# Graph network: mean edge aggregation, then max-stabilised attention over edge windows

A Trainium2 kernel in raw Bass, and a series of changes to it. Each change is traced through the code, then its result is given.

The kernel walks the edges in groups of `P * J` = 1664 and scatters each group into a `W`-wide window of destination nodes, using one-hot matrices and TensorE matmuls. A first phase adds edge features and counts into `sums_norms`, and a chunked node phase then forms means, a softplus update, normalised features and the projected queries in `QK`. An attention phase gathers source rows by indirect DMA and computes scores in PSUM. It keeps a running maximum per node in `top`, rescales the earlier sums and adds the weighted rows, and a last phase projects the sums and writes the output. The five engines run separate programs in one block and are ordered only by counting semaphores. Several SBUF buffers (`work`, `rows`, `onehot`) and PSUM pairs (`pA` to `pD`) are reused from phase to phase.

## The inputs

The reference program's inputs, by name, type and shape:

~~~text
x: float32 [6250, 128]
src: int32 [206250]
dst: int32 [206250]
edge_attr_128: float32 [206250, 128]
L0_gnn_global_feats: float32 [256, 64]
L0_gnn_W: float32 [128, 320]
L1_gnn_Wq: float32 [128, 128]
L1_gnn_Wk: float32 [128, 128]
L1_gnn_Wv: float32 [128, 128]
L1_gnn_Wp: float32 [128, 128]
L1_gnn_bp: float32 [128]
~~~

## The kernel

This version passes the check below. Parts that the changes do not touch are left out, as marked.

~~~python
from contextlib import ExitStack
import concourse.bass as bass
from concourse import mybir
F32 = mybir.dt.float32
BF16 = mybir.dt.bfloat16
I32 = mybir.dt.int32
ALU = mybir.AluOpType
ACT = mybir.ActivationFunctionType
AX = mybir.AxisListType
P = 128
J = 13
GROUP = P * J
W = 56
WS = 64
NT = 125
CT = 5
PAIR = 2
NODE_START = 6
POOL_TILES = 11
RING = 4
BIG = 1.0e30
CLIP = 1.9287498479639178e-22
LN_EPS = 1e-5
LN2 = 0.6931471805599453
def build(nc, x, src, dst, edge_attr, global_feats, W0, Wq, Wk, Wv, Wp, bp, out):
    N, D = x.shape
    E = src.shape[0]
    GF = global_feats.shape[1]
    assert D == P and N % (NT * CT) == 0
    G = -(-E // GROUP)
    LAST = E - GROUP
    REPEATED = (G - 1) * GROUP - LAST
    assert G % RING == 0 and G % 2 == 0 and 0 <= REPEATED < GROUP and G <= P
    TILES = N // NT
    CHUNKS = TILES // CT
    CN = CT * NT
    NW = -(-N // W)
    PAIRS = TILES // PAIR
    assert TILES % PAIR == 0 and NODE_START + PAIRS <= G // RING
    FIRST = 512
    NPAD = N + W
    SCALE = float(D) ** -0.5
    x_t = x.rearrange("(t p) d -> p t d", p=NT)
    out_t = out.rearrange("(t p) d -> p t d", p=NT)
    def group_edges(g):
        return edge_attr[bass.ds(g * GROUP, GROUP), :].rearrange("(p j) d -> p j d", j=J)
    def group_sources(g):
        return src[bass.ds(g * GROUP, GROUP)].rearrange("(p j) -> p j", j=J)
    with ExitStack() as ctx:
        def sb(name, shape, dt=F32):
            return ctx.enter_context(nc.sbuf_tensor(name, shape, dt))
        def ps(name, shape, dt=F32):
            return ctx.enter_context(nc.psum_tensor(name, shape, dt))
        def sem(name):
            return ctx.enter_context(nc.semaphore(name))
        h_table = nc.dram_tensor("h_table", [N, D], F32, kind="Internal").ap()
# ... lines 57 to 83 left out
        X = sb("X", [NT, TILES, D])
        sums_norms = sb("sums_norms", [P, 2, NPAD])
        acc = sums_norms[:, 0, :]
        norm = sums_norms[:, 1, :]
        top = sb("top", [P, NPAD])
        QK = sb("QK", [P, NPAD])
        dst_i = QK[:, 0:G * J].bitcast(I32)
# ... lines 91 to 98 left out
        onehot16 = [work[:, 3 * J * D + i * J * W // 2:3 * J * D + (i + 1) * J * W // 2].bitcast(BF16)
                    .rearrange("p (j n) -> p j n", n=W) for i in range(RING)]
        def upper(t):
            return t.bitcast(BF16)[:, :, 1:2 * D:2]
        rowsT = work[:, 0:J * P].rearrange("p (j e) -> p j e", e=P)
        unmask, masked, centred, probs = (
            work[:, J * P + i * J * W:J * P + (i + 1) * J * W].rearrange("p (j n) -> p j n", n=W)
            for i in range(4))
        onehot = sb("onehot", [P, 2, J, W])
        tile_top = sb("tile_top", [P, W])
        group_top = sb("group_top", [W, 1])
        prob_sum = sb("prob_sum", [P, W])
        new_top = sb("new_top", [P, W])
        drop = sb("drop", [P, W])
        inverse = sb("inverse", [NT, 2, CT])
        rescale = sb("rescale", [P, 2, W])
        sum1, negmean1, squares1, var1, rstd1, newton1, shift1 = (
            sb(f"ln1_{what}", [NT, TILES]) for what in
            ("sum", "negmean", "squares", "var", "rstd", "newton", "shift"))
# ... lines 118 to 120 left out
        def chunk_buffer(slot, half, parts=P):
            return rows[0:parts, slot].rearrange("p j d -> p (j d)")[:, half * 6 * D:half * 6 * D + CT * D]\
                .rearrange("p (t d) -> p t d", d=D)
        def flat(chunk):
            return chunk.rearrange("p t d -> p (t d)")[:, 0:CN]
        def by_tile(flat_chunk):
            return flat_chunk.rearrange("p (t n) -> p t n", n=NT)
# ... lines 128 to 134 left out
        inverse_count = flat(chunk_buffer(3, 1))
        correction = work[:, 0:CN]
        spare = onehot[:, :, :, :].rearrange("p s j n -> p (s j n)")
        h1 = spare[0:NT, 0:PAIR * D].rearrange("p (t d) -> p t d", d=D)
        h1T = spare[:, PAIR * D:PAIR * D + PAIR * NT]
        unused = spare[0:NT, 3 * PAIR * D:(3 * PAIR + CT) * D].rearrange("p (t d) -> p t d", d=D)
        agg_sumT = [rows[:, i].rearrange("p j d -> p (j d)")[:, 0:2 * CN].rearrange("p (s n) -> p s n", n=CN)
                    for i in range(2)]
        h_in = [chunk_buffer(2, 0, NT), chunk_buffer(2, 1, NT)]
        y = [chunk_buffer(3, 0, NT), chunk_buffer(3, 1, NT)]
        pA = ps("pA", [P, 2, 512])
        pB = ps("pB", [P, 2, 512])
        pC = ps("pC", [P, 2, 512])
        pD = ps("pD", [P, 2, 512])
        def two_banks(t):
            return t[:, :, :].rearrange("p b n -> p (b n)")
        def node_tiles(t, width=P):
            return two_banks(t)[:, 0:CT * P].rearrange("p (t d) -> p t d", d=P)[:, :, 0:width]
        scores_ps = [two_banks(t)[:, 0:J * WS].rearrange("p (j n) -> p j n", n=WS)[:, :, 0:W] for t in (pB, pC)]
        turned_ps = pD[0:W, 0, 0:P]
        spread_ps = pD[:, 0, P:P + W]
        agg_ps = pD[:, 1, 0:W]
        dst_loaded = sem("dst_loaded")
        x_loaded = sem("x_loaded")
        weights_loaded = sem("weights_loaded")
        edges_loaded = [sem(f"edges_loaded{i}") for i in range(RING)]
        const_made = sem("const_made")
        zeroed = sem("zeroed")
        weight_turned = sem("weight_turned")
# ... lines 164 to 195 left out
        inverse_used = sem("inverse_used")
        mean_turn = sem("mean_turn")
        correction_step = sem("correction_step")
        mean_ready = sem("mean_ready")
# ... lines 200 to 211 left out
        h2T_ready = sem("h2T_ready")
        qk_ready = sem("qk_ready")
        qk_stored = sem("qk_stored")
        cleared = sem("cleared")
        qk_padded = sem("qk_padded")
        srcs_loaded = [sem(f"srcs_loaded{i}") for i in range(RING)]
        gather_turn = sem("gather_turn")
        gathered = [sem(f"gathered{i}") for i in range(RING)]
        rows_turned = sem("rows_turned")
        rowsT_ready = sem("rowsT_ready")
        scores_ready = sem("scores_ready")
        hot_ready = sem("hot_ready")
        unmask_ready = sem("unmask_ready")
        masked_ready = sem("masked_ready")
        tile_top_ready = sem("tile_top_ready")
        top_turn = sem("top_turn")
        top_turned = sem("top_turned")
        group_top_ready = sem("group_top_ready")
        top_spread = sem("top_spread")
        new_top_ready = sem("new_top_ready")
        drop_ready = sem("drop_ready")
        rescale_ready = sem("rescale_ready")
        top_stored = sem("top_stored")
        centred_ready = sem("centred_ready")
        exp_ready = sem("exp_ready")
# ... lines 237 to 254 left out
        GATHER = 16 * J
        WIDE = G
        def wait_if(eng, s, value):
            if not isinstance(value, int) or value > 0:
                eng.wait_ge(s, value)
        def over_tiles(row, n=W):
            return row.unsqueeze(1).to_broadcast([P, J, n])
        def over_window(cols):
            return cols.unsqueeze(2).to_broadcast([P, J, W])
        def load_base(eng, g):
            return eng.value_load(base_i[0:1, bass.ds(g, 1)], min_val=0, max_val=N - 1)
        def load_wide(eng):
            return eng.value_load(wide_i[0:1, 0:1], min_val=0, max_val=1)
        block = ctx.enter_context(nc.Block())
        @block.sync
        def _(sp):
# ... lines 271 to 279 left out
            def load_edges(source, slot, free):
                wait_if(sp, sums_ready, free)
                sp.dma_start(rows[:, slot], source).then_inc(edges_loaded[slot], 16)
# ... lines 283 to 300 left out
            def load_sources(source, slot, engine_done):
                for s, value in engine_done:
                    wait_if(sp, s, value)
                sp.dma_start(srcs[:, slot], source).then_inc(srcs_loaded[slot], 16)
# ... lines 305 to 317 left out
            def load_h(c, slot):
                sp.dma_start(h_in[slot], h_table_t[:, bass.ds(c * CT, CT), :]).then_inc(h_in_loaded[slot], 16)
            def store_y(c, slot):
                sp.wait_ge(y_ready, c + 1)
                sp.dma_start(out_t[:, bass.ds(c * CT, CT), :], y[slot]).then_inc(out_stored[slot], 16)
            sp.wait_ge(all_added, 1)
            load_h(0, 0)
            load_h(1, 1)
            with sp.Fori(0, CHUNKS // 2 - 1) as k:
                for i in range(2):
                    store_y(k * 2 + i, i)
                    load_h(k * 2 + i + 2, i)
            for i in range(2):
                store_y(CHUNKS - 2 + i, i)
            for i in range(2):
                sp.wait_ge(out_stored[i], 16 * (CHUNKS // 2))
        @block.gpsimd
        def _(pool):
            pool.memset(ident[:, :], 0.0).then_inc(const_made, 1)
            pool.memset(ones[:, :], 1.0).then_inc(const_made, 1)
            pool.memset(ones16[:, :], 1.0).then_inc(const_made, 1)
            pool.iota(window_iota[:, :], pattern=[[1, W]], base=0, channel_multiplier=0,
                      allow_small_or_imprecise_dtypes=True).then_inc(const_made, 1)
            pool.wait_ge(const_made, 4)
            pool.affine_select(out=ident[:, :], in_=ident[:, :], compare_op=ALU.not_equal, fill=1.0, base=0,
                               pattern=[[-1, P]], channel_multiplier=1).then_inc(const_made, 1)
            pool.memset(sums_norms[:, :, :], 0.0).then_inc(zeroed, 1)
            pool.wait_ge(prep, 3)
            pool.affine_select(out=dst_f[:, (G - 1) * J:G * J], in_=dst_f[:, (G - 1) * J:G * J],
                               compare_op=ALU.is_ge, fill=-1.0, base=-REPEATED, pattern=[[1, J]],
                               channel_multiplier=J).then_inc(repeated_masked, 1)
            pool.memset(QK[:, N:NPAD], 0.0).then_inc(qk_padded, 1)
            def split_lowest(slot, m, used):
                pool.wait_ge(residue_ready, m + 1)
                wait_if(pool, sums_ready, used)
                pool.tensor_tensor(lowest[slot][:, 0:POOL_TILES], residue[slot][:, 0:POOL_TILES],
                                   upper(residue[slot])[:, 0:POOL_TILES], ALU.subtract) \
                    .then_inc(lowest_ready, 1)
# ... lines 356 to 365 left out
            def mean_features(c):
                pool.wait_ge(inverse_ready, c + 1)
                wait_if(pool, mean_ready, c)
                pool.sem_inc(mean_turn, 1)
                pool.tensor_tensor(correction, norm[:, bass.ds(c * CN, CN)], inverse_count, ALU.mult) \
                    .then_inc(correction_step, 1)
                pool.tensor_tensor(part_mean, acc[:, bass.ds(c * CN, CN)], inverse_count, ALU.mult) \
                    .then_inc(inverse_used, 1)
                pool.wait_ge(correction_step, c * 2 + 1)
                pool.sem_inc(mean_turn, 1)
                pool.tensor_scalar(correction, correction, -1.0, 2.0, ALU.mult, ALU.add) \
                    .then_inc(correction_step, 1)
                pool.wait_ge(correction_step, c * 2 + 2)
                pool.wait_ge(inverse_used, c + 1)
                wait_if(pool, update_mm, c)
                pool.tensor_tensor(meanT, part_mean, correction, ALU.mult).then_inc(mean_ready, 1)
            mean_features(0)
            with pool.Fori(1, CHUNKS) as c:
                mean_features(c)
            pool.wait_ge(update_ready, CHUNKS)
            pool.memset(top[:, :], -BIG).then_inc(cleared, 1)
            pool.memset(sums_norms[:, :, :], 0.0).then_inc(cleared, 1)
            last_row = pool.to_reg(N - 1)
            def gather(slot, loads, free):
                pool.wait_ge(srcs_loaded[slot], loads)
                wait_if(pool, agg_ready, free)
                pool.sem_inc(gather_turn, 1)
                for j in range(J):
                    pool.indirect_dma_start(
                        out=rows[:, slot, j, :], out_offset=None, in_=h_table,
                        in_offset=bass.IndirectOffsetOnAxis(ap=srcs[:, slot, j:j + 1], axis=0),
                        bounds_check=last_row).then_inc(gathered[slot], 16)
            pool.wait_ge(h2_stored, 16 * CHUNKS)
            pool.wait_ge(x1_ready, CHUNKS)
            gather(0, 16, 0)
            gather(1, 16, 0)
            pool.wait_ge(qk_ready, CHUNKS)
            gather(2, 16, 0)
            gather(3, 16, 0)
            with pool.Fori(1, G // RING) as k:
                for i in range(RING):
                    gather(i, (k + 1) * 16, k * RING + (i - RING + 1))
            with pool.If(wide > 0):
                with pool.Fori(0, G) as g:
                    gather(0, (g + G // RING + 1) * 16, WIDE + g * NW)
            def add_bias(slot, c, loads):
                pool.wait_ge(h_in_loaded[slot], loads)
                pool.tensor_tensor(h_in[slot], h_in[slot], bp_rep[:, :].unsqueeze(1).to_broadcast([NT, CT, P]),
                                   ALU.add).then_inc(bias_added, 1)
            for i in range(2):
                add_bias(i, i, 16)
            with pool.Fori(1, CHUNKS // 2) as k:
                for i in range(2):
                    add_bias(i, k * 2 + i, (k + 1) * 16)
        @block.tensor
        def _(pe):
            pe.wait_ge(const_made, 5)
            pe.wait_ge(weights_loaded, 16 * 7)
            pe.transpose(pA[:, 0, 0:P], W0_sb[:, 0:D], ident[:, :])
            pe.transpose(pA[:, 0, P:2 * P], W0_sb[:, D:2 * D], ident[:, :])
            pe.transpose(pA[0:GF, 0, 2 * P:3 * P], W0_sb[:, 2 * D:2 * D + GF], ident[:, :])
            pe.transpose(pA[:, 0, 3 * P:4 * P], Wp_sb[:, :], ident[:, :]).then_inc(weight_turned, 1)
            pe.matmul(pA[:, 1, 0:P], Wq_sb[:, :], Wk_sb[:, :], start=True, stop=True).then_inc(weight_turned, 1)
            pe.wait_ge(weight_copied, 4)
            pe.matmul(pB[:, 0, 0:P], Wv_sb[:, :], WpT[:, :], start=True, stop=True)
            pe.matmul(pB[:, 0, P:P + 1], WgT[:, :], g0[:, :], start=True, stop=True).then_inc(weight_turned, 1)
            pe.wait_ge(prep, 3)
            pe.transpose(pD[0:G, 0, 0:P], low_p[:, :], ident[:, :])
            pe.transpose(pD[0:G, 0, P:2 * P], high_p[:, :], ident[:, :]).then_inc(bounds_turned, 1)
            pe.wait_ge(prep, 6)
            pe.matmul(pD[:, 1, 0:G], ones[0:G, :], low_diag[:, :], start=True, stop=True).then_inc(bounds_turned, 1)
            pe.transpose(pD[0:1, 1, P:P + G], high[:, :], ident[0:G, 0:G]).then_inc(bounds_turned, 1)
            def sums(slot, edge_slot, hot, loads, n, m, lag):
                pe.wait_ge(edges_loaded[edge_slot], loads)
# ... lines 440 to 455 left out
            def turn_h1(p):
                pe.wait_ge(h1_ready, p + 1)
                wait_if(pe, h1T_ready, p)
                for t in range(PAIR):
                    mm = pe.transpose(pC[:, 0, t * P:t * P + NT], h1[:, t, :], ident[0:NT, 0:NT])
                mm.then_inc(h1_turned, 1)
            def project_nodes(p):
                pe.wait_ge(h1T_ready, p + 1)
                wait_if(pe, node_part_stored, p)
                pe.matmul(pD[:, 0, 0:PAIR * NT], WnT[:, :], h1T, start=True, stop=True) \
                    .then_inc(node_part_ready, 1)
            def edge_round(k, pair=None):
                for i in range(RING):
                    sums(i % 2, i, onehot16[i], (k + 1) * 16, k * RING + i, k * RING + i, 2)
                    if pair is not None and i == 0:
                        turn_h1(pair)
                    if pair is not None and i == 2:
                        project_nodes(pair)
# ... lines 474 to 488 left out
            def project_mean(c):
                pe.wait_ge(mean_ready, c + 1)
                wait_if(pe, update_ready, c)
                pe.matmul(pB[:, 0, 0:FIRST], WeT[:, :], meanT[:, 0:FIRST], start=True, stop=True)
                pe.matmul(pB[:, 1, 0:CN - FIRST], WeT[:, :], meanT[:, FIRST:CN],
                          start=True, stop=True).then_inc(update_mm, 1)
            def turn_update(c):
                pe.wait_ge(softp_summed, c + 1)
                wait_if(pe, x1_ready, c)
                for t in range(CT):
                    mm = pe.transpose(node_tiles(pA)[0:NT, t, :], by_tile(softp)[:, t, :], ident[:, :])
                mm.then_inc(softp_turned, 1)
            def query(c):
# ... lines 502 to 509 left out
                pe.matmul(pD[:, 1, 0:CN - FIRST], Wqk[:, :], h2T[:, FIRST:CN],
                          start=True, stop=True).then_inc(qk_ready, 1)
            pe.wait_ge(sums_added, G)
            pe.wait_ge(node_part_stored, PAIRS)
# ... lines 514 to 518 left out
            query(0)
            with pe.Fori(2, CHUNKS - 1) as c:
                turn_update(c)
                project_mean(c + 1)
                query(c - 1)
            turn_update(CHUNKS - 1)
            query(CHUNKS - 2)
            query(CHUNKS - 1)
            pe.wait_ge(qk_stored, CHUNKS)
            pe.wait_ge(qk_padded, 1)
            TURNS = [range(0, 4), range(4, 7), range(7, 10), range(10, 13)]
            def turn_rows(rows_slot, gathers, m, turns):
                if turns[0] == 0:
                    pe.wait_ge(gathered[rows_slot], gathers)
                for q in turns:
                    wait_if(pe, rowsT_ready, m * 4 + q - 1)
                    for a, j in enumerate(TURNS[q]):
                        mm = pe.transpose(pA[:, q % 2, a * P:(a + 1) * P], rows[:, rows_slot, j, :], ident[:, :])
                    mm.then_inc(rows_turned, 1)
            def scores(slot, base, n, m, lag):
                pe.wait_ge(rowsT_ready, m * 4 + 4)
                wait_if(pe, masked_ready, n - lag + 1)
                for j in range(J):
                    mm = pe.matmul(scores_ps[slot][:, j, :], rowsT[:, j, :], QK[:, bass.ds(base, W)],
                                   start=True, stop=True)
                mm.then_inc(scores_ready, 1)
            def turn_top(n):
                pe.wait_ge(tile_top_ready, n + 1)
                wait_if(pe, new_top_ready, n)
                pe.sem_inc(top_turn, 1)
                pe.transpose(turned_ps, tile_top[:, :], ident[:, :]).then_inc(top_turned, 1)
            def spread_top(n):
                pe.wait_ge(const_made, 5)
                pe.wait_ge(group_top_ready, n + 1)
                pe.transpose(spread_ps, group_top[:, :].to_broadcast([W, P]), ident[0:W, 0:W]) \
                    .then_inc(top_spread, 1)
            def aggregate(rows_slot, n, tiles):
                if tiles[0] == 0:
                    pe.wait_ge(probs_ready, n + 1)
                    wait_if(pe, agg_added, n)
                for j in tiles:
                    mm = pe.matmul(agg_ps, rows[:, rows_slot, j, :], probs[:, j, :],
                                   start=(j == 0), stop=(j == J - 1))
                if tiles[-1] == J - 1:
                    mm.then_inc(agg_ready, 1)
            ALL, EARLY, LATE = range(J), range(0, 6), range(6, J)
            def edge_step(i, g, next_gathers, first=False, last=False):
                scores(i % 2, load_base(pe, g), g, g, 2)
                if not last:
                    turn_rows((i + 1) % RING, next_gathers, g + 1, (0, 1))
                if not first:
                    aggregate((i - 1) % RING, g - 1, EARLY)
                if not last:
                    turn_rows((i + 1) % RING, next_gathers, g + 1, (2, 3))
                turn_top(g)
                if not first:
                    aggregate((i - 1) % RING, g - 1, LATE)
                spread_top(g)
            turn_rows(0, GATHER, 0, (0, 1, 2, 3))
            for g in range(RING):
                edge_step(g, g, (2 if g == RING - 1 else 1) * GATHER, first=(g == 0))
            with pe.Fori(1, G // RING - 1) as k:
                for i in range(RING):
                    edge_step(i, k * RING + i, (k + (2 if i == RING - 1 else 1)) * GATHER)
            for i in range(RING):
                edge_step(i, G - RING + i, G // RING * GATHER, last=(i == RING - 1))
# ... lines 585 to 594 left out
            def project_aggregate(i, c):
                pe.wait_ge(aggT_ready, c + 1)
                wait_if(pe, y_step, (c - 1) * CT)
                for t in range(CT):
                    mm = pe.matmul(pD[0:NT, i, t:t + 1], by_tile(agg_sumT[i][:, 1, :])[:, t, :], ones[:, 0:1],
                                   start=True, stop=True)
                mm.then_inc(sum_mm, 1)
# ... lines 602 to 605 left out
            for i in range(2):
                project_aggregate(i, i)
            with pe.Fori(1, CHUNKS // 2) as k:
                for i in range(2):
                    project_aggregate(i, k * 2 + i)
        @block.scalar
        def _(act):
            def root(v, r, turn):
                act.wait_ge(var_ready, turn)
                act.activation(r[:, :], v[:, :], ACT.Ln).then_inc(log_ready, 1)
                act.wait_ge(log_ready, turn)
                act.activation(r[:, :], r[:, :], ACT.Exp, scale=-0.5).then_inc(root_ready, 1)
            act.preload_act_table_set("natural_log_exp_and_others")
            act.wait_ge(x_loaded, 16)
            def tile_sums(c):
                if not isinstance(c, int):
                    act.wait_ge(tile_sums_ready, c * CT)
                    act.sem_inc(sums_turn, 1)
                for t in range(CT):
                    act.activation(unused[:, t, :], X[:, bass.ds(c * CT + t, 1), :].squeeze(1), ACT.Copy,
                                   accum_out=sum1[:, bass.ds(c * CT + t, 1)]).then_inc(tile_sums_ready, 1)
            tile_sums(0)
            with act.Fori(1, CHUNKS) as c:
                tile_sums(c)
            act.wait_ge(tile_sums_ready, TILES)
            act.activation(negmean1[:, :], sum1[:, :], ACT.Copy, scale=-1.0 / D).then_inc(mean1_ready, 1)
            act.wait_ge(mean1_ready, 1)
            def tile_squares(c):
                if not isinstance(c, int):
                    act.wait_ge(squares_ready, c * CT)
                    act.sem_inc(sums_turn, 1)
                for t in range(CT):
                    act.activation(unused[:, t, :], X[:, bass.ds(c * CT + t, 1), :].squeeze(1), ACT.Square,
                                   bias=negmean1[:, bass.ds(c * CT + t, 1)],
                                   accum_out=squares1[:, bass.ds(c * CT + t, 1)]).then_inc(squares_ready, 1)
            tile_squares(0)
            with act.Fori(1, CHUNKS) as c:
                tile_squares(c)
            root(var1, rstd1, 1)
            def node_part(p):
# ... lines 646 to 657 left out
                act.wait_ge(node_part_ready, p + 1)
                act.sem_inc(node_part_turn, 1)
                act.activation(top[:, bass.ds(p * PAIR * NT, PAIR * NT)], pD[:, 0, 0:PAIR * NT], ACT.Identity,
                               bias=global_part[:, 0:1]).then_inc(node_part_stored, 1)
            act.wait_ge(weight_copied, 7)
            node_part(0)
            with act.Fori(1, PAIRS) as p:
                node_part(p)
            act.wait_ge(base_ready, 1)
            wide = load_wide(act)
            def log_counts(c):
                act.wait_ge(counts_bounded, 1 if isinstance(c, int) and c == 0 else 2)
                wait_if(act, inverse_ready, c)
                act.sem_inc(log_count_turn, 1)
                act.activation(log_count, norm[:, bass.ds(c * CN, CN)], ACT.Ln).then_inc(log_count_ready, 1)
            def invert_counts(c):
                act.wait_ge(log_count_ready, c + 1)
                wait_if(act, inverse_used, c)
                act.activation(inverse_count, log_count, ACT.Exp, scale=-1.0).then_inc(inverse_ready, 1)
            def exp_part(c):
                act.wait_ge(update_ready, c + 1)
                wait_if(act, softp_turned, c)
                act.activation(softp, updateT, ACT.Abs).then_inc(softp_step, 1)
                act.wait_ge(softp_step, c * 2 + 1)
                act.activation(softp, softp, ACT.Exp, scale=-1.0).then_inc(softp_step, 1)
            def log_part(c):
                act.wait_ge(softp_step, c * 2 + 2)
                act.activation(softp, softp, ACT.Ln, bias=1.0).then_inc(softp_ready, 1)
            def store_query(c):
                act.wait_ge(qk_ready, c + 1)
                act.wait_ge(stats_ready, 1)
                act.activation(QK[:, bass.ds(c * CN, CN)], two_banks(pD)[:, 0:CN], ACT.Copy,
                               scale=SCALE).then_inc(qk_stored, 1)
            def make_h2(c):
# ... lines 692 to 694 left out
                wait_if(act, h2_stored, c * 16)
                act.sem_inc(h2_turn, 1)
                for t in range(CT):
                    a = act.activation(h2[:, t, :], X[:, bass.ds(c * CT + t, 1), :].squeeze(1), ACT.Relu,
                                       bias=shift2[:, t:t + 1], scale=rstd2[:, t:t + 1])
                a.then_inc(h2_ready, 1)
            def update_chunk(c, before=2, after=3):
                exp_part(c)
                if after >= 2:
                    invert_counts(c + 2)
                log_part(c)
                if after >= 3:
                    log_counts(c + 3)
                if before >= 2:
                    store_query(c - 2)
                if before >= 1:
                    make_h2(c - 1)
# ... lines 712 to 725 left out
            TURNS = [range(0, 4), range(4, 7), range(7, 10), range(10, 13)]
            def copy_rowsT(m, n):
                for q, tiles in enumerate(TURNS):
                    act.wait_ge(rows_turned, m * 4 + q + 1)
                    if q == 0:
                        wait_if(act, scores_ready, n)
                    a, b = tiles[0], tiles[-1] + 1
                    act.activation(rowsT[:, a:b, :],
                                   pA[:, q % 2, 0:(b - a) * P].rearrange("p (j e) -> p j e", e=P),
                                   ACT.Copy).then_inc(rowsT_ready, 1)
            def exps(slot, n, lag):
                act.wait_ge(drop_ready, n + 1)
                wait_if(act, scaled, n - lag + 1)
                act.activation(rescale[:, slot], drop[:, :], ACT.Exp).then_inc(rescale_ready, 1)
                act.wait_ge(centred_ready, n + 1)
                act.activation(centred, centred, ACT.Exp).then_inc(exp_ready, 1)
# ... lines 742 to 758 left out
            def copy_sums(i, c):
                wait_if(act, out_mm, c - 1)
                act.wait_ge(all_added, 1)
                act.activation(agg_sumT[i], sums_norms[:, :, bass.ds(c * CN, CN)], ACT.Copy).then_inc(aggT_ready, 1)
            for i in range(2):
                copy_sums(i, i)
            with act.Fori(1, CHUNKS // 2) as k:
                for i in range(2):
                    copy_sums(i, k * 2 + i)
        @block.vector
        def _(dve):
# ... lines 770 to 772 left out
            by_group = dst_f[:, :].rearrange("p (g j) -> p g j", j=J)
            dve.tensor_reduce(low_p[:, :], by_group, AX.X, ALU.min).then_inc(prep, 1)
            dve.tensor_reduce(high_p[:, :], by_group, AX.X, ALU.max).then_inc(prep, 1)
            dve.wait_ge(weight_turned, 1)
            dve.tensor_copy(WnT[:, :], pA[:, 0, 0:P]).then_inc(weight_copied, 1)
            dve.tensor_copy(WeT[:, :], pA[:, 0, P:2 * P]).then_inc(weight_copied, 1)
            dve.tensor_copy(WgT[:, :], pA[0:GF, 0, 2 * P:3 * P]).then_inc(weight_copied, 1)
            dve.tensor_copy(WpT[:, :], pA[:, 0, 3 * P:4 * P]).then_inc(weight_copied, 1)
            dve.wait_ge(weight_turned, 2)
            dve.tensor_copy(Wqk[:, :], pA[:, 1, 0:P]).then_inc(weight_copied, 1)
            dve.wait_ge(bounds_turned, 1)
            dve.tensor_reduce(low[:, :], pD[0:G, 0, 0:P], AX.X, ALU.min).then_inc(prep, 1)
            dve.tensor_reduce(high[:, :], pD[0:G, 0, P:2 * P], AX.X, ALU.max).then_inc(prep, 1)
            dve.wait_ge(prep, 5)
            dve.wait_ge(const_made, 5)
            dve.tensor_scalar(low_diag[:, :], ident[0:G, 0:G], low[:, 0:1], None, ALU.mult).then_inc(prep, 1)
            dve.wait_ge(bounds_turned, 3)
            dve.tensor_copy(base_i[:, :], pD[0:1, 1, 0:G]).then_inc(prep, 1)
            dve.tensor_copy(span_row[:, :], pD[0:1, 1, 0:G]).then_inc(prep, 1)
            dve.wait_ge(prep, 8)
            dve.tensor_tensor(span_row[:, :], pD[0:1, 1, P:P + G], span_row[:, :], ALU.subtract).then_inc(prep, 1)
            dve.wait_ge(prep, 9)
            dve.tensor_reduce(widest[:, :], span_row[:, :], AX.X, ALU.max).then_inc(prep, 1)
            dve.wait_ge(prep, 10)
            dve.tensor_scalar(wide_i[:, :], widest[:, :], float(W), None, ALU.is_ge).then_inc(base_ready, 1)
            dve.wait_ge(repeated_masked, 1)
            dve.tensor_tensor(dst_w[:, :].rearrange("p (g j) -> p g j", j=J), by_group,
                              pD[:, 1, 0:G].unsqueeze(2).to_broadcast([P, G, J]), ALU.subtract).then_inc(prep, 1)
            dve.wait_ge(weight_turned, 3)
            dve.tensor_copy(Wvp[:, :], pB[:, 0, 0:P]).then_inc(weight_copied, 1)
# ... lines 803 to 805 left out
            def make_onehot(hot, cols, used, ready):
                wait_if(dve, sums_ready, used)
                dve.tensor_tensor(hot, over_tiles(window_iota[:, :]), over_window(cols),
                                  ALU.is_equal).then_inc(ready, 1)
            def split_residue(slot, edge_slot, loads, used):
                dve.wait_ge(edges_loaded[edge_slot], loads)
                wait_if(dve, sums_ready, used)
                dve.tensor_tensor(residue[slot], rows[:, edge_slot], upper(rows[:, edge_slot]), ALU.subtract) \
                    .then_inc(residue_ready, 1)
            def split_rest(slot, m, used):
                dve.wait_ge(residue_ready, m + 1)
                wait_if(dve, sums_ready, used)
                dve.tensor_tensor(lowest[slot][:, POOL_TILES:J], residue[slot][:, POOL_TILES:J],
                                  upper(residue[slot])[:, POOL_TILES:J], ALU.subtract).then_inc(lowest_rest_ready, 1)
            def add_sums(slot, base, n):
                dve.wait_ge(sums_ready, n + 1)
                wait_if(dve, sums_added, n)
                a = sums_norms[:, :, bass.ds(base, W)]
                dve.tensor_tensor(a, a, pA[:, slot, 0:2 * W].rearrange("p (s n) -> p s n", n=W), ALU.add) \
                    .then_inc(sums_added, 1)
            def group_cols(t, g):
                return t[:, bass.ds(g * J, J)]
            def edge_parts(i, g, loads):
                make_onehot(onehot16[i], group_cols(dst_w, g), g - RING + 1, onehot_ready)
                split_residue(i % 2, i, loads, g - 1)
            def edge_round(k, first=False):
                for i in range(RING):
                    g = k * RING + i
                    edge_parts(i, g, (k + 1) * 16)
                    if not first or i >= 2:
                        add_sums(i % 2, load_base(dve, g - 2), g - 2)
                    split_rest(i % 2, g, g - 1)
# ... lines 838 to 860 left out
            def next_window(step_sem):
                dve.tensor_scalar(rel[:, :], rel[:, :], float(W), None, ALU.subtract).then_inc(step_sem, 1)
            with dve.If(wide > 0):
                dve.tensor_scalar(wide_f, dst_f[:, :], 1.0, None, ALU.add).then_inc(wide_step, 1)
                dve.wait_ge(wide_step, 1)
                dve.scalar_tensor_tensor(out=wide_f, in0=dst_w[:, :], scalar=float(W), in1=wide_f, op0=ALU.is_ge,
                                         op1=ALU.mult).then_inc(wide_step, 1)
                dve.wait_ge(wide_step, 2)
                dve.tensor_scalar(wide_f, wide_f, 1.0, None, ALU.subtract).then_inc(wide_step, 1)
                dve.wait_ge(wide_step, 3)
                with dve.Fori(0, G) as g:
# ... lines 872 to 882 left out
            def make_update(c):
                dve.wait_ge(stats_ready, 1)
                dve.wait_ge(update_mm, c + 1)
                wait_if(dve, softp_ready, c)
                wait_if(dve, softp_summed, c)
                dve.tensor_tensor(updateT, two_banks(pB)[:, 0:CN], top[:, bass.ds(c * CN, CN)], ALU.add) \
                    .then_inc(update_ready, 1)
            def sum_softplus(c):
                dve.wait_ge(softp_ready, c + 1)
                dve.scalar_tensor_tensor(out=softp, in0=updateT, scalar=0.0, in1=softp,
                                         op0=ALU.max, op1=ALU.add).then_inc(softp_summed, 1)
            def scale_h2(c):
                wait_if(dve, h2_ready, c)
                newton_root(var2[:, :], rstd2[:, :], newton2[:, :], c + 2)
                dve.scalar_tensor_tensor(out=shift2[:, :], in0=mean2[:, :], scalar=-0.5, in1=rstd2[:, :],
                                         op0=ALU.mult, op1=ALU.mult).then_inc(ln2_ready, 1)
            def add_update(c):
                dve.wait_ge(stats_ready, 1)
                dve.wait_ge(softp_turned, c + 1)
                xc = X[:, bass.ds(c * CT, CT), :]
                dve.scalar_tensor_tensor(out=xc, in0=node_tiles(pA)[0:NT], scalar=-LN2, in1=xc,
                                         op0=ALU.add, op1=ALU.add).then_inc(x1_ready, 1)
# ... lines 905 to 923 left out
            def copy_h2T(c):
                dve.wait_ge(h2_turned, c + 1)
                wait_if(dve, qk_ready, c)
                dve.tensor_copy(by_tile(h2T), node_tiles(pC, NT)).then_inc(h2T_ready, 1)
            def update_chunk(c, first=False, last=False):
                sum_softplus(c)
                if not first:
                    scale_h2(c - 1)
                add_update(c)
                if not last:
                    make_update(c + 1)
                statistics(c)
                if not first:
                    copy_h2T(c - 1)
            dve.wait_ge(sums_added, G)
            for first, n in ((0, CN), (CN, NPAD - CN)):
                dve.tensor_scalar(norm[:, first:first + n], norm[:, first:first + n], 1.0, None, ALU.max) \
                    .then_inc(counts_bounded, 1)
            dve.wait_ge(node_part_stored, PAIRS)
            make_update(0)
            update_chunk(0, first=True)
            update_chunk(1)
            with dve.Fori(2, CHUNKS - 1) as c:
                update_chunk(c)
            update_chunk(CHUNKS - 1, last=True)
            scale_h2(CHUNKS - 1)
            copy_h2T(CHUNKS - 1)
            dve.wait_ge(cleared, 2)
            def make_mask(slot, cols, n, lag):
                wait_if(dve, probs_ready, n - lag + 1)
                dve.tensor_tensor(onehot[:, slot], over_tiles(window_iota[:, :]), over_window(cols),
                                  ALU.is_equal).then_inc(hot_ready, 1)
                dve.wait_ge(hot_ready, n + 1)
                wait_if(dve, masked_ready, n)
                dve.tensor_scalar(unmask, onehot[:, slot], 1.0, BIG, ALU.subtract, ALU.mult) \
                    .then_inc(unmask_ready, 1)
            def mask_scores(slot, n):
                dve.wait_ge(unmask_ready, n + 1)
                dve.wait_ge(scores_ready, n + 1)
                wait_if(dve, centred_ready, n)
                dve.tensor_tensor(masked, scores_ps[slot], unmask, ALU.add).then_inc(masked_ready, 1)
                dve.wait_ge(masked_ready, n + 1)
                wait_if(dve, top_turned, n)
                dve.tensor_reduce(tile_top[:, :], masked.rearrange("p j n -> p n j"), AX.X, ALU.max) \
                    .then_inc(tile_top_ready, 1)
            def reduce_top(n):
                dve.wait_ge(top_turned, n + 1)
                wait_if(dve, top_spread, n)
                dve.tensor_reduce(group_top[:, :], turned_ps, AX.X, ALU.max).then_inc(group_top_ready, 1)
            def centre(base, n):
                dve.wait_ge(top_spread, n + 1)
                wait_if(dve, top_stored, n)
                wait_if(dve, centred_ready, n)
                window_top = top[:, bass.ds(base, W)]
                dve.tensor_tensor(new_top[:, :], window_top, spread_ps, ALU.max).then_inc(new_top_ready, 1)
                dve.wait_ge(new_top_ready, n + 1)
                wait_if(dve, rescale_ready, n)
                dve.tensor_tensor(drop[:, :], window_top, new_top[:, :], ALU.subtract).then_inc(drop_ready, 1)
                wait_if(dve, probs_ready, n)
                dve.tensor_tensor(centred, masked, over_tiles(new_top[:, :]), ALU.subtract) \
                    .then_inc(centred_ready, 1)
                dve.wait_ge(drop_ready, n + 1)
                dve.tensor_scalar(window_top, new_top[:, :], 0.0, None, ALU.add).then_inc(top_stored, 1)
            def weigh(slot, n):
                dve.wait_ge(exp_ready, n + 1)
                wait_if(dve, agg_ready, n)
                dve.scalar_tensor_tensor(out=probs, in0=centred, scalar=CLIP,
                                         in1=onehot[:, slot], op0=ALU.max, op1=ALU.mult).then_inc(probs_ready, 1)
                dve.wait_ge(probs_ready, n + 1)
                wait_if(dve, norm_added, n)
                dve.tensor_reduce(prob_sum[:, :], probs.rearrange("p j n -> p n j"), AX.X, ALU.add) \
                    .then_inc(prob_sum_ready, 1)
            def add_aggregate(slot, base, n):
# ... lines 997 to 1000 left out
                dve.tensor_tensor(a, a, rescale[:, slot:slot + 1].to_broadcast([P, 2, W]), ALU.mult) \
                    .then_inc(scaled, 1)
                a, s = acc[:, bass.ds(base, W)], norm[:, bass.ds(base, W)]
                dve.wait_ge(scaled, n + 1)
                dve.wait_ge(prob_sum_ready, n + 1)
                dve.tensor_tensor(s, s, prob_sum[:, :], ALU.add).then_inc(norm_added, 1)
                dve.wait_ge(agg_ready, n + 1)
                dve.tensor_tensor(a, a, agg_ps, ALU.add).then_inc(agg_added, 1)
            def edge_step(i, g, first=False, last=False):
                mask_scores(i, g)
                if not last:
# ... lines 1012 to 1042 left out
            def finish(slot, c, stored):
# ... lines 1044 to 1058 left out
                dve.scalar_tensor_tensor(out=y[slot], in0=y[slot], scalar=0.0, in1=X[:, bass.ds(c * CT, CT), :],
                                         op0=ALU.max, op1=ALU.add).then_inc(y_ready, 1)
            dve.wait_ge(agg_added, G)
            dve.wait_ge(norm_added, G)
# ... lines 1063 to 1068 left out
_INS = ["x", "src", "dst", "edge_attr_128", "L0_gnn_global_feats", "L0_gnn_W", "L1_gnn_Wq", "L1_gnn_Wk",
        "L1_gnn_Wv", "L1_gnn_Wp", "L1_gnn_bp"]
def kernel(**inputs):
# ... lines 1072 to 1077 left out
    for name in _INS:
        a = _np.ascontiguousarray(inputs[name])
        arrays[f"in_{name}_dram"] = a
        args.append(nc.dram_tensor(f"in_{name}_dram", a.shape, _mybir.dt.from_np(a.dtype), kind="ExternalInput").ap())
    out = nc.dram_tensor("out_dram", inputs["x"].shape, F32, kind="ExternalOutput").ap()
# ... lines 1083 to 1086 left out
~~~

## The check

Each version is built for the chip and then run in the instruction-level simulator with its race detector on. The run must end, and the outputs must be finite and agree with the reference within bounds. A version can fail by a data race (a PSUM bank conflict among them), a semaphore race, a deadlock, NaN or inf, wrong values, a read of memory that it has not written, or a refusal by the build. The simulator fills memory that was never written with NaN and refuses most reads of bytes that still belong to an earlier tile.

## Change 1, to the kernel above

~~~diff
--- before.py
+++ after.py
@@ -10,7 +10,7 @@
 P = 128
 J = 13
 GROUP = P * J
-W = 56
+W = 58
 WS = 64
 NT = 125
 CT = 5
@@ -105,7 +105,7 @@
             work[:, J * P + i * J * W:J * P + (i + 1) * J * W].rearrange("p (j n) -> p j n", n=W)
             for i in range(4))
         onehot = sb("onehot", [P, 2, J, W])
-        tile_top = sb("tile_top", [P, W])
+        tile_top = sb("tile_top", [P, P])
         group_top = sb("group_top", [W, 1])
         prob_sum = sb("prob_sum", [P, W])
         new_top = sb("new_top", [P, W])
@@ -151,7 +151,7 @@
         def node_tiles(t, width=P):
             return two_banks(t)[:, 0:CT * P].rearrange("p (t d) -> p t d", d=P)[:, :, 0:width]
         scores_ps = [two_banks(t)[:, 0:J * WS].rearrange("p (j n) -> p j n", n=WS)[:, :, 0:W] for t in (pB, pC)]
-        turned_ps = pD[0:W, 0, 0:P]
+        turned_ps = pD[:, 0, 0:P]
         spread_ps = pD[:, 0, P:P + W]
         agg_ps = pD[:, 1, 0:W]
         dst_loaded = sem("dst_loaded")
@@ -545,10 +545,9 @@
             def turn_top(n):
                 pe.wait_ge(tile_top_ready, n + 1)
                 wait_if(pe, new_top_ready, n)
-                pe.sem_inc(top_turn, 1)
                 pe.transpose(turned_ps, tile_top[:, :], ident[:, :]).then_inc(top_turned, 1)
             def spread_top(n):
-                pe.wait_ge(const_made, 5)
+                pe.wait_ge(const_made, 6)
                 pe.wait_ge(group_top_ready, n + 1)
                 pe.transpose(spread_ps, group_top[:, :].to_broadcast([W, P]), ident[0:W, 0:W]) \
                     .then_inc(top_spread, 1)
@@ -615,7 +614,6 @@
                 act.activation(r[:, :], v[:, :], ACT.Ln).then_inc(log_ready, 1)
                 act.wait_ge(log_ready, turn)
                 act.activation(r[:, :], r[:, :], ACT.Exp, scale=-0.5).then_inc(root_ready, 1)
-            act.preload_act_table_set("natural_log_exp_and_others")
             act.wait_ge(x_loaded, 16)
             def tile_sums(c):
                 if not isinstance(c, int):
@@ -666,7 +664,7 @@
             act.wait_ge(base_ready, 1)
             wide = load_wide(act)
             def log_counts(c):
-                act.wait_ge(counts_bounded, 1 if isinstance(c, int) and c == 0 else 2)
+                act.wait_ge(counts_bounded, 1)
                 wait_if(act, inverse_ready, c)
                 act.sem_inc(log_count_turn, 1)
                 act.activation(log_count, norm[:, bass.ds(c * CN, CN)], ACT.Ln).then_inc(log_count_ready, 1)
@@ -784,7 +782,7 @@
             dve.tensor_reduce(low[:, :], pD[0:G, 0, 0:P], AX.X, ALU.min).then_inc(prep, 1)
             dve.tensor_reduce(high[:, :], pD[0:G, 0, P:2 * P], AX.X, ALU.max).then_inc(prep, 1)
             dve.wait_ge(prep, 5)
-            dve.wait_ge(const_made, 5)
+            dve.wait_ge(const_made, 6)
             dve.tensor_scalar(low_diag[:, :], ident[0:G, 0:G], low[:, 0:1], None, ALU.mult).then_inc(prep, 1)
             dve.wait_ge(bounds_turned, 3)
             dve.tensor_copy(base_i[:, :], pD[0:1, 1, 0:G]).then_inc(prep, 1)
@@ -936,9 +934,7 @@
                 if not first:
                     copy_h2T(c - 1)
             dve.wait_ge(sums_added, G)
-            for first, n in ((0, CN), (CN, NPAD - CN)):
-                dve.tensor_scalar(norm[:, first:first + n], norm[:, first:first + n], 1.0, None, ALU.max) \
-                    .then_inc(counts_bounded, 1)
+            dve.tensor_scalar(norm, norm, 1.0, None, ALU.max).then_inc(counts_bounded, 1)
             dve.wait_ge(node_part_stored, PAIRS)
             make_update(0)
             update_chunk(0, first=True)
@@ -964,12 +960,12 @@
                 dve.tensor_tensor(masked, scores_ps[slot], unmask, ALU.add).then_inc(masked_ready, 1)
                 dve.wait_ge(masked_ready, n + 1)
                 wait_if(dve, top_turned, n)
-                dve.tensor_reduce(tile_top[:, :], masked.rearrange("p j n -> p n j"), AX.X, ALU.max) \
+                dve.tensor_reduce(tile_top[:, 0:W], masked.rearrange("p j n -> p n j"), AX.X, ALU.max) \
                     .then_inc(tile_top_ready, 1)
             def reduce_top(n):
                 dve.wait_ge(top_turned, n + 1)
                 wait_if(dve, top_spread, n)
-                dve.tensor_reduce(group_top[:, :], turned_ps, AX.X, ALU.max).then_inc(group_top_ready, 1)
+                dve.tensor_reduce(group_top[:, :], turned_ps[0:W, :], AX.X, ALU.max).then_inc(group_top_ready, 1)
             def centre(base, n):
                 dve.wait_ge(top_spread, n + 1)
                 wait_if(dve, top_stored, n)
~~~

The change raises `W` from 56 to 58, widens `tile_top` and `turned_ps` to 128 columns and partitions, raises two `const_made` waits to 6, and drops `top_turn`'s increment, the table preload and the two-part count bounding. Two things are to be checked: whether `const_made` receives six increments, and whether columns `W` to `P` of `tile_top` are written before `turn_top` transposes them.

`const_made` is raised by 1 on five Pool instructions: the memsets of `ident`, `ones` and `ones16`, the `iota`, and the `affine_select` on `ident` that follows `pool.wait_ge(const_made, 4)`. They bring it to 5. PE's first wait still asks for 5, so the weight transposes run, and DVE gets through `low` and `high` and past `dve.wait_ge(prep, 5)`. It then meets `dve.wait_ge(const_made, 6)` and stops, one increment short.

`low_diag` therefore never raises `prep`, and PE stops at `pe.wait_ge(prep, 6)`. Pool can go no further than `split_lowest`, whose `residue_ready` comes from DVE's `split_residue`, behind the stopped wait on DVE's in-order queue. Pool's five increments are already spent, so DVE, PE and Pool all stay parked.

For `tile_top`, the `tensor_reduce` writes `tile_top[:, 0:W]`, 58 columns, while `turn_top` transposes 128. The reduction leaves 70 of the transposed columns unfilled. That read belongs to the attention loop, far behind the parked wait, so the deadlock is met first.

Verdict: it deadlocks.

Result: the version deadlocked.

~~~text
DeadlockException: Deadlock detected!
simulate(): machine quiescent with 25 timeline(s) still parked — deadlock:
  core 0 I-3059: parked on SemWait { wait: SyncWait { sync_type: semaphore, id: 129, ant_name: Some("var_ready"), wait_mode: sem_ge_imm, wait_value: Some(1), wait_reg: None }, receive_overhead_ns: 8 }
  core 0 I-3061: parked on DeviceAcquire { device: Engine { engine: Activation, component: WAIT_STAGE }, role: OTHER, parts: DeviceParts { mask: 65535, mode: 0 } }
  core 0 I-3063: parked on DeviceAcquire { device: Engine { engine: Activation, component: WAIT_STAGE }, role: OTHER, parts: DeviceParts { mask: 65535, mode: 0 } }
  core 0 I-326: parked on SemWait { wait: SyncWait { sync_type: semaphore, id: 116, ant_name: Some("residue_ready"), wait_mode: sem_ge_imm, wait_value: Some(1), wait_reg: None }, receive_overhead_ns: 35 }
[cut]
~~~

## Change 2, to the kernel above

~~~diff
--- before.py
+++ after.py
@@ -10,7 +10,7 @@
 P = 128
 J = 13
 GROUP = P * J
-W = 56
+W = 58
 WS = 64
 NT = 125
 CT = 5
@@ -105,7 +105,7 @@
             work[:, J * P + i * J * W:J * P + (i + 1) * J * W].rearrange("p (j n) -> p j n", n=W)
             for i in range(4))
         onehot = sb("onehot", [P, 2, J, W])
-        tile_top = sb("tile_top", [P, W])
+        tile_top = sb("tile_top", [P, P])
         group_top = sb("group_top", [W, 1])
         prob_sum = sb("prob_sum", [P, W])
         new_top = sb("new_top", [P, W])
@@ -151,7 +151,7 @@
         def node_tiles(t, width=P):
             return two_banks(t)[:, 0:CT * P].rearrange("p (t d) -> p t d", d=P)[:, :, 0:width]
         scores_ps = [two_banks(t)[:, 0:J * WS].rearrange("p (j n) -> p j n", n=WS)[:, :, 0:W] for t in (pB, pC)]
-        turned_ps = pD[0:W, 0, 0:P]
+        turned_ps = pD[:, 0, 0:P]
         spread_ps = pD[:, 0, P:P + W]
         agg_ps = pD[:, 1, 0:W]
         dst_loaded = sem("dst_loaded")
@@ -224,7 +224,6 @@
         unmask_ready = sem("unmask_ready")
         masked_ready = sem("masked_ready")
         tile_top_ready = sem("tile_top_ready")
-        top_turn = sem("top_turn")
         top_turned = sem("top_turned")
         group_top_ready = sem("group_top_ready")
         top_spread = sem("top_spread")
@@ -336,9 +335,10 @@
             pool.memset(ident[:, :], 0.0).then_inc(const_made, 1)
             pool.memset(ones[:, :], 1.0).then_inc(const_made, 1)
             pool.memset(ones16[:, :], 1.0).then_inc(const_made, 1)
+            pool.memset(tile_top[:, :], 0.0).then_inc(const_made, 1)
             pool.iota(window_iota[:, :], pattern=[[1, W]], base=0, channel_multiplier=0,
                       allow_small_or_imprecise_dtypes=True).then_inc(const_made, 1)
-            pool.wait_ge(const_made, 4)
+            pool.wait_ge(const_made, 5)
             pool.affine_select(out=ident[:, :], in_=ident[:, :], compare_op=ALU.not_equal, fill=1.0, base=0,
                                pattern=[[-1, P]], channel_multiplier=1).then_inc(const_made, 1)
             pool.memset(sums_norms[:, :, :], 0.0).then_inc(zeroed, 1)
@@ -396,12 +396,10 @@
                         in_offset=bass.IndirectOffsetOnAxis(ap=srcs[:, slot, j:j + 1], axis=0),
                         bounds_check=last_row).then_inc(gathered[slot], 16)
             pool.wait_ge(h2_stored, 16 * CHUNKS)
+            pool.wait_ge(qk_ready, CHUNKS)
             pool.wait_ge(x1_ready, CHUNKS)
-            gather(0, 16, 0)
-            gather(1, 16, 0)
-            pool.wait_ge(qk_ready, CHUNKS)
-            gather(2, 16, 0)
-            gather(3, 16, 0)
+            for g in range(RING):
+                gather(g, 16, 0)
             with pool.Fori(1, G // RING) as k:
                 for i in range(RING):
                     gather(i, (k + 1) * 16, k * RING + (i - RING + 1))
@@ -419,7 +417,7 @@
                     add_bias(i, k * 2 + i, (k + 1) * 16)
         @block.tensor
         def _(pe):
-            pe.wait_ge(const_made, 5)
+            pe.wait_ge(const_made, 6)
             pe.wait_ge(weights_loaded, 16 * 7)
             pe.transpose(pA[:, 0, 0:P], W0_sb[:, 0:D], ident[:, :])
             pe.transpose(pA[:, 0, P:2 * P], W0_sb[:, D:2 * D], ident[:, :])
@@ -545,10 +543,9 @@
             def turn_top(n):
                 pe.wait_ge(tile_top_ready, n + 1)
                 wait_if(pe, new_top_ready, n)
-                pe.sem_inc(top_turn, 1)
                 pe.transpose(turned_ps, tile_top[:, :], ident[:, :]).then_inc(top_turned, 1)
             def spread_top(n):
-                pe.wait_ge(const_made, 5)
+                pe.wait_ge(const_made, 6)
                 pe.wait_ge(group_top_ready, n + 1)
                 pe.transpose(spread_ps, group_top[:, :].to_broadcast([W, P]), ident[0:W, 0:W]) \
                     .then_inc(top_spread, 1)
@@ -615,7 +612,6 @@
                 act.activation(r[:, :], v[:, :], ACT.Ln).then_inc(log_ready, 1)
                 act.wait_ge(log_ready, turn)
                 act.activation(r[:, :], r[:, :], ACT.Exp, scale=-0.5).then_inc(root_ready, 1)
-            act.preload_act_table_set("natural_log_exp_and_others")
             act.wait_ge(x_loaded, 16)
             def tile_sums(c):
                 if not isinstance(c, int):
@@ -666,7 +662,7 @@
             act.wait_ge(base_ready, 1)
             wide = load_wide(act)
             def log_counts(c):
-                act.wait_ge(counts_bounded, 1 if isinstance(c, int) and c == 0 else 2)
+                act.wait_ge(counts_bounded, 1)
                 wait_if(act, inverse_ready, c)
                 act.sem_inc(log_count_turn, 1)
                 act.activation(log_count, norm[:, bass.ds(c * CN, CN)], ACT.Ln).then_inc(log_count_ready, 1)
@@ -784,7 +780,7 @@
             dve.tensor_reduce(low[:, :], pD[0:G, 0, 0:P], AX.X, ALU.min).then_inc(prep, 1)
             dve.tensor_reduce(high[:, :], pD[0:G, 0, P:2 * P], AX.X, ALU.max).then_inc(prep, 1)
             dve.wait_ge(prep, 5)
-            dve.wait_ge(const_made, 5)
+            dve.wait_ge(const_made, 6)
             dve.tensor_scalar(low_diag[:, :], ident[0:G, 0:G], low[:, 0:1], None, ALU.mult).then_inc(prep, 1)
             dve.wait_ge(bounds_turned, 3)
             dve.tensor_copy(base_i[:, :], pD[0:1, 1, 0:G]).then_inc(prep, 1)
@@ -936,9 +932,7 @@
                 if not first:
                     copy_h2T(c - 1)
             dve.wait_ge(sums_added, G)
-            for first, n in ((0, CN), (CN, NPAD - CN)):
-                dve.tensor_scalar(norm[:, first:first + n], norm[:, first:first + n], 1.0, None, ALU.max) \
-                    .then_inc(counts_bounded, 1)
+            dve.tensor_scalar(norm, norm, 1.0, None, ALU.max).then_inc(counts_bounded, 1)
             dve.wait_ge(node_part_stored, PAIRS)
             make_update(0)
             update_chunk(0, first=True)
@@ -964,12 +958,12 @@
                 dve.tensor_tensor(masked, scores_ps[slot], unmask, ALU.add).then_inc(masked_ready, 1)
                 dve.wait_ge(masked_ready, n + 1)
                 wait_if(dve, top_turned, n)
-                dve.tensor_reduce(tile_top[:, :], masked.rearrange("p j n -> p n j"), AX.X, ALU.max) \
+                dve.tensor_reduce(tile_top[:, 0:W], masked.rearrange("p j n -> p n j"), AX.X, ALU.max) \
                     .then_inc(tile_top_ready, 1)
             def reduce_top(n):
                 dve.wait_ge(top_turned, n + 1)
                 wait_if(dve, top_spread, n)
-                dve.tensor_reduce(group_top[:, :], turned_ps, AX.X, ALU.max).then_inc(group_top_ready, 1)
+                dve.tensor_reduce(group_top[:, :], turned_ps[0:W, :], AX.X, ALU.max).then_inc(group_top_ready, 1)
             def centre(base, n):
                 dve.wait_ge(top_spread, n + 1)
                 wait_if(dve, top_stored, n)
~~~

The change raises `W` to 58, widens `tile_top` and `turned_ps` with a memset counted on `const_made`, removes `top_turn` and the table preload, bounds `norm` in one instruction, and starts all gathers after `qk_ready`. Two things are to be checked: whether every `W`-sized view fits its buffer or bank at 58, and whether all of `tile_top` is written before `turn_top` reads it.

In `scores_ps` each of the 13 outputs owns `WS` = 64 words, eight to a 512-word bank, so 58 columns stay inside one bank. In bank 0 of `pD`, `turned_ps` takes columns 0 to 127 and `spread_ps` 128 to 185; `agg_ps` accumulates in bank 1. `add_sums` reads 116 of 512 columns. `NPAD = N + W` grows too, so a window from base N - 1 ends one column before its last. Each `onehot16` view is 13 · 58 / 2 = 377 words, exactly 754 BF16 values. `onehot` has 1508 words, and its highest alias `unused` ends at 1408.

The memset of `tile_top` fills all 128 columns and counts on `const_made` with three other memsets, the `iota` and the `affine_select`: six. PE waits for 6 before its first transpose. DVE waits for 6 before `low_diag`, long before the reduction rewrites columns 0 to 57. Columns 58 to 127 stay zero, and `turned_ps[0:W, :]` leaves out the partitions they land on.

One instruction now bounds all of `norm`, so `counts_bounded` at 1 covers every chunk. PE issues every `query` before its first `turn_rows`, so holding all gathers behind `qk_ready` closes no circle.

Verdict: it passes the check.

Result: the version passed the check.

## Change 3, on top of change 2

~~~diff
--- before.py
+++ after.py
@@ -335,10 +335,9 @@
             pool.memset(ident[:, :], 0.0).then_inc(const_made, 1)
             pool.memset(ones[:, :], 1.0).then_inc(const_made, 1)
             pool.memset(ones16[:, :], 1.0).then_inc(const_made, 1)
-            pool.memset(tile_top[:, :], 0.0).then_inc(const_made, 1)
             pool.iota(window_iota[:, :], pattern=[[1, W]], base=0, channel_multiplier=0,
                       allow_small_or_imprecise_dtypes=True).then_inc(const_made, 1)
-            pool.wait_ge(const_made, 5)
+            pool.wait_ge(const_made, 4)
             pool.affine_select(out=ident[:, :], in_=ident[:, :], compare_op=ALU.not_equal, fill=1.0, base=0,
                                pattern=[[-1, P]], channel_multiplier=1).then_inc(const_made, 1)
             pool.memset(sums_norms[:, :, :], 0.0).then_inc(zeroed, 1)
@@ -396,10 +395,12 @@
                         in_offset=bass.IndirectOffsetOnAxis(ap=srcs[:, slot, j:j + 1], axis=0),
                         bounds_check=last_row).then_inc(gathered[slot], 16)
             pool.wait_ge(h2_stored, 16 * CHUNKS)
+            pool.wait_ge(x1_ready, CHUNKS)
+            gather(0, 16, 0)
+            gather(1, 16, 0)
             pool.wait_ge(qk_ready, CHUNKS)
-            pool.wait_ge(x1_ready, CHUNKS)
-            for g in range(RING):
-                gather(g, 16, 0)
+            gather(2, 16, 0)
+            gather(3, 16, 0)
             with pool.Fori(1, G // RING) as k:
                 for i in range(RING):
                     gather(i, (k + 1) * 16, k * RING + (i - RING + 1))
~~~

The change removes the memset of `tile_top`, lowers Pool's own `const_made` wait from 5 to 4, and issues the first two gathers before the wait on `qk_ready`. Two things are to be checked: whether columns `W` to `P` of `tile_top` are written before `turn_top` transposes them, and whether the increments of `const_made` reach the value that every engine waits for.

`tile_top` is 128 columns wide. The `tensor_reduce` in `mask_scores` writes `tile_top[:, 0:W]`, columns 0 to 57, and `turn_top` transposes `tile_top[:, :]`. With the memset gone, the reduction leaves 70 of the columns that the transpose reads unfilled. That read lies in the attention loop, behind everything PE does first.

`const_made` is raised on the memsets of `ident`, `ones` and `ones16`, on the `iota`, and on the `affine_select`: five increments. Pool's wait for 4 passes and the count ends at 5. PE's program opens with `pe.wait_ge(const_made, 6)`, so PE stops before its first weight transpose.

`weight_turned` then stays at 0, and DVE stops at `dve.wait_ge(weight_turned, 1)`. Pool can go no further than `split_lowest`, because `residue_ready` comes from `split_residue`, which DVE calls after that wait. ACT cannot pass `act.wait_ge(weight_copied, 7)`, which counts DVE's copies. PE waits for a sixth increment that no instruction makes, DVE waits for PE and Pool for DVE, with Pool's five already spent: all three are stopped before any transpose of `tile_top`.

Verdict: it deadlocks.

Result: the version deadlocked.

~~~text
DeadlockException: Deadlock detected!
simulate(): machine quiescent with 17 timeline(s) still parked — deadlock:
  core 0 I-3059: parked on SemWait { wait: SyncWait { sync_type: semaphore, id: 129, ant_name: Some("var_ready"), wait_mode: sem_ge_imm, wait_value: Some(1), wait_reg: None }, receive_overhead_ns: 8 }
  core 0 I-3061: parked on DeviceAcquire { device: Engine { engine: Activation, component: WAIT_STAGE }, role: OTHER, parts: DeviceParts { mask: 65535, mode: 0 } }
  core 0 I-3063: parked on DeviceAcquire { device: Engine { engine: Activation, component: WAIT_STAGE }, role: OTHER, parts: DeviceParts { mask: 65535, mode: 0 } }
  core 0 I-326: parked on SemWait { wait: SyncWait { sync_type: semaphore, id: 116, ant_name: Some("residue_ready"), wait_mode: sem_ge_imm, wait_value: Some(1), wait_reg: None }, receive_overhead_ns: 35 }
[cut]
~~~
